# A change to a kernel

A Trainium2 kernel in raw Bass. Each change is traced through the code before it is run; then its result is given, and at the end why.

## The inputs

The reference program's inputs, by name, type and shape:

~~~text
L0_attn_hidden_states: float32 [2, 1024, 1024]
L0_attn_Wqkv: float32 [3072, 1024]
L0_attn_q_ln_w: float32 [1024]
L0_attn_q_ln_b: float32 [1024]
L0_attn_k_ln_w: float32 [1024]
L0_attn_k_ln_b: float32 [1024]
L0_attn_Wout: float32 [1024, 1024]
L0_ffn_weight_real: float32 [1024, 1024]
L0_ffn_bias: float32 [1024]
~~~

## The kernel

This version passes the check below. Parts that the changes do not touch are left out, as marked.

~~~python
from contextlib import ExitStack
import concourse.bass as bass
from concourse import mybir
F32, F16, BF16, U16 = mybir.dt.float32, mybir.dt.float16, mybir.dt.bfloat16, mybir.dt.uint16
ALU = mybir.AluOpType
ACT = mybir.ActivationFunctionType
AX = mybir.AxisListType.X
P = 128
BATCH, SEQ, DM = 2, 1024, 1024
HEADS, DH = 32, 32
TOK = BATCH * SEQ
NT = TOK // P
KT = DM // P
QT = SEQ // P
HALF = 512
LN_EPS = 1e-5
CLIP = 8.0
SX = 256.0
# ... lines 19 to 26 stand in the diff
    return 16 * j + 16
def tile_loop(eng, step):
    step(0, 0, 0, first=True)
    with eng.Fori(0, NT // 2 - 1) as it:
        step(it * 2 + 1, 1, it)
        step(it * 2 + 2, 0, it + 1)
    step(NT - 1, 1, NT // 2 - 1)
def staggered_loop(eng, step):
    for t in range(2):
        step(t, t, 0, t)
    with eng.Fori(1, NT // 2 - 1) as it:
        for p in range(2):
            step(it * 2 + p, p, it, None)
    for t in range(NT - 2, NT):
        step(t, t % 2, t // 2, t)
def build_program(nc, x, wqkv_t, wout_t, wffn_t, ffn_bias, q_w, q_b, k_w, k_b,
# ... lines 43 to 56 stand in the diff
            return arena[:, at:at + n // 2].bitcast(F16)
        at = 0
        idh = f16(at, P); at += P // 2
        idb = arena[:, at:at + P // 2].bitcast(BF16); at += P // 2
        mnat = arena[:, at:at + P // 2].bitcast(BF16); at += P // 2
        mtr = arena[:, at:at + P // 2].bitcast(BF16); at += P // 2
        ones = f32(at, P); at += P
        START = at
        at = START
# ... lines 66 to 72 stand in the diff
        u = [f32(at + s * DM, DM) for s in range(2)]; at += 2 * DM
        split_at = at
        xh = [f16(split_at + s * DM, DM) for s in range(2)]
# ... lines 76 to 78 left out
        turn_at = at
        fb = [f32(turn_at + s * DM, DM) for s in range(2)]
        xb = [f32(turn_at + (2 + s) * DM, DM) for s in range(2)]
        tbuf = [f16(turn_at + s * DM, 2 * DM).rearrange("p (j t) -> p j t", j=HEADS // 2)
                for s in range(2)]; at += 4 * DM
        vst_at = at
        alpha = f32(vst_at, DM)
# ... lines 86 to 133 stand in the diff
        def bank16(b):
            return ps[:, b, :].bitcast(F16)
        def sem(name):
            return ctx.enter_context(nc.semaphore(name))
        const_ld = sem("const_ld")
        bc_ld = sem("bc_ld")
        x_ld = [sem(f"x_ld{s}") for s in range(2)]
        w_ld = [sem(f"w_ld{s}") for s in range(2)]
# ... lines 142 to 153 stand in the diff
        ones_set = sem("ones_set")
        alpha_set = sem("alpha_set")
        nb_part = sem("nb_part")
        w_hi = sem("w_hi")
        w_lo = sem("w_lo")
        abs_used = sem("abs_used")
        bn_part = sem("bn_part")
        stats = sem("stats")
        ve_done = sem("ve_done")
        pow_done = sem("pow_done")
        rstd_done = sem("rstd_done")
        xn_done = sem("xn_done")
        xh_done = sem("xh_done")
        xl_done = sem("xl_done")
        xt_done = sem("xt_done")
        xth_out = sem("xth_out")
        xtl_out = sem("xtl_out")
        xb_done = sem("xb_done")
        base_done = sem("base_done")
        mm_done = sem("mm_done")
        mm_out = sem("mm_out")
        uw_done = sem("uw_done")
        u_done = sem("u_done")
        hi_done = sem("hi_done")
        lo_done = sem("lo_done")
        qt_done = sem("qt_done")
        qt_out = sem("qt_out")
        vh_done = sem("vh_done")
        vl_done = sem("vl_done")
        ones_v = sem("ones_v")
        nat_done = sem("nat_done")
        nat_out = sem("nat_out")
        negm_done = sem("negm_done")
        st_done = sem("st_done")
        exp_done = sem("exp_done")
# ... lines 189 to 198 stand in the diff
        oth_out = sem("oth_out")
        otl_out = sem("otl_out")
        c_done = sem("c_done")
        c_out = sem("c_out")
        w_src = [wffn_t, wqkv_t[:, 0:DM], wqkv_t[:, DM:2 * DM], wqkv_t[:, 2 * DM:3 * DM], wout_t]
        F, Q, K, V, WO = range(5)
        LNQ = {Q: "q", K: "k"}
        STEPS = 2 * HEADS
        NAT = [[(0, 0, P, 0), (1, 0, 2 * P, P)], [(2, 0, 3 * P, 0)], [(3, 0, 4 * P, 0)]]
# ... lines 208 to 214 stand in the diff
        block = ctx.enter_context(nc.Block())
        @block.sync
        def _(sp):
# ... lines 218 to 224 left out
            def load_w(blk, t, p, j):
                sp.wait_ge(w_hi, slot_free(t + NT * blk))
                sp.wait_ge(w_lo, slot_free(t + NT * blk))
                sp.dma_start(stage[p], w_src[blk][bass.ds(j * P, P), p * HALF:(p + 1) * HALF])\
                  .then_inc(w_ld[p], 16)
# ... lines 230 to 250 left out
                store_base(NT - 2 + p, p)
            for blk in (K, V):
# ... lines 253 to 279 stand in the diff
                sp.dma_start(ks[s][DH:2 * DH], hk[0:DH]).then_inc(head_ld[s], 16)
                sp.dma_start(ks[s][2 * DH:4 * DH], hk).then_inc(head_ld[s], 16)
                sp.dma_start(ks[s][0:4], ex).then_inc(head_ld[s], 16)
                sp.dma_start(qs[s][DH:3 * DH], hq).then_inc(head_ld[s], 16)
# ... lines 284 to 317 stand in the diff
                  .then_inc(base_ld[p], 16)
# ... lines 319 to 328 stand in the diff
                store_out(NT - 2 + p, p)
            for p in range(2):
# ... lines 331 to 337 stand in the diff
                nc.gpsimd.memset(col, value).then_inc(setup, 1)
            pool.wait_ge(setup, 5)
            def variance_plus(g, p, eps):
                pool.wait_ge(stats, ready(g))
                nc.gpsimd.tensor_tensor(var_eps[p], mv[p][:, 1:2], eps, ALU.add).then_inc(ve_done, 1)
# ... lines 343 to 360 left out
            for blk in (Q, K):
                def qk_step(t, p, j, first=False):
# ... lines 363 to 367 left out
                    nc.gpsimd.tensor_tensor(qhl[p][:, :, 1, :],
                                            u[p].rearrange("p (h d) -> p h d", h=HEADS),
                                            qhl[p][:, :, 0, :], ALU.subtract).then_inc(lo_done, 1)
                tile_loop(pool, qk_step)
            for s in range(2):
                pool.wait_ge(base_st[s], stored(NT // 2))
            for s in range(2):
# ... lines 375 to 394 stand in the diff
                dst = wsl[blk % 2][:, bass.ds(j, 1), 0, p * HALF:(p + 1) * HALF]\
                    .rearrange("p o n -> p (o n)")
                if blk == F:
                    nc.scalar.activation(dst, stage[p], ACT.Sign).then_inc(w_hi, 1)
# ... lines 399 to 454 left out
            def v_step(t, p, j, first=False):
                split_hi(WO, t, p, j)
                if first:
                    turn_out(k_scr, 2 * NT - 1, NT - 1, 1, NT - 1)
                act.wait_ge(mm_out, ready(t + NT * V))
                act.wait_ge(v_st[p], stored(j))
# ... lines 461 to 498 stand in the diff
                nc.scalar.activation(ot[p][:, :, 0, :],
                                     bank16(4 + 2 * p).rearrange("p (k t) -> p k t", k=KT),
                                     ACT.Copy).then_inc(oth_out, 1)
# ... lines 502 to 517 stand in the diff
            def split_lo(blk, t, p, j):
                g = t + NT * blk
                dve.wait_ge(w_hi, ready(g))
# ... lines 521 to 583 left out
            for blk in (Q, K):
                def qk_step(t, p, j, first=False):
# ... lines 586 to 591 left out
                    dve.wait_ge(lo_done, slot_free(q))
                    nc.vector.scalar_tensor_tensor(u[p], xc[p], mv[p][:, 0:1], w, ALU.subtract, ALU.mult)\
                      .then_inc(uw_done, 1)
                    dve.wait_ge(uw_done, q + 1)
# ... lines 596 to 602 stand in the diff
                dve.wait_ge(vh_done, ready(t))
                nc.vector.scalar_tensor_tensor(vst[p][:, :, DH:2 * DH],
# ... lines 605 to 669 stand in the diff
                for r in range(4):
# ... lines 671 to 681 stand in the diff
                dve.wait_ge(out_st[p], stored(j))
                nc.vector.scalar_tensor_tensor(outc[p], banks(2 * p, 2), 1.0 / (SX * SW), basec[p],
                                               ALU.mult, ALU.add).then_inc(c_out, 1)
            def ot_low(t, p):
                dve.wait_ge(ott_done, ready(t))
                dve.wait_ge(c_done, slot_free(t))
                nc.vector.tensor_copy(ot[p][:, :, 1, :],
                                      bank16(5 + 2 * p).rearrange("p (k t) -> p k t", k=KT))\
                  .then_inc(otl_out, 1)
# ... lines 691 to 701 stand in the diff
                c_out_step(NT - 2 + p, p, NT // 2 - 1)
        @block.tensor
# ... lines 704 to 710 stand in the diff
            for j in range(KT):
                for p in range(2):
                    pe.wait_ge(w_lo, ready(2 * j + p))
# ... lines 714 to 716 left out
            def turn_x(t, p):
                pe.wait_ge(xl_done, ready(t))
                pe.wait_ge(xth_out, slot_free(t))
                pe.wait_ge(xtl_out, slot_free(t))
                for c, part in enumerate((xh[p], xl[p])):
                    for k in range(KT):
# ... lines 723 to 729 stand in the diff
                        for c in range(2):
                            ins = nc.tensor.matmul(dst[c], lhs(k, a),
# ... lines 732 to 745 stand in the diff
                    pe.wait_ge(xth_out, ready(t - 1))
                    pe.wait_ge(xtl_out, ready(t - 1))
# ... lines 748 to 753 left out
            def turn_qk(q, p):
                pe.wait_ge(lo_done, ready(q))
                pe.wait_ge(qt_out, slot_free(q))
                for m in range(HEADS // 2):
                    src = qhl[p][:, 2 * m:2 * m + 2, :, :].rearrange("p h s d -> p (h s d)")
# ... lines 759 to 777 stand in the diff
                    if diagonal:
                        ins = nc.tensor.matmul(dst[:, width - P:width], idb, mnat, start=False, stop=True)
                ins.then_inc(nat_done, 1)
# ... lines 781 to 852 stand in the diff
            b_step((0, STEPS - 2), last=True)
            b_step((0, STEPS - 1), last=True, final=True)
            for i in range(QT):
                with_v((0, STEPS - 1), i)
            def turn_o(t, p):
# ... lines 858 to 860 left out
                for c, part in enumerate((oh[p], ol[p])):
                    for k in range(KT):
                        ins = nc.tensor.transpose(bank16(4 + 2 * p + c)[:, k * P:(k + 1) * P],
                                                  part[:, k * P:(k + 1) * P], idh)
                ins.then_inc(ott_done, 1)
            def out_product(t, p):
                pe.wait_ge(oth_out, ready(t))
                pe.wait_ge(otl_out, ready(t))
# ... lines 869 to 883 stand in the diff
def _constants():
    import numpy as np
    eye = np.eye(P)
    later = np.arange(P)[None, :] > np.arange(P)[:, None]
    nat = np.where(later, -1e30, 0.0)
# ... lines 889 to 924 left out
~~~

## The check

Each version is built for the chip and then run in the instruction-level simulator with its race detector on. The run must end, and the outputs must be finite and agree with the reference within bounds. A version can fail by a data race, a semaphore race, a deadlock, NaN or inf, wrong values, a read of memory that it has not written, or a refusal by the build. The simulator fills memory that was never written with NaN and refuses most reads of bytes that still belong to an earlier tile.

## Change 1, to the kernel above

~~~diff
--- before.py
+++ after.py
@@ -19,8 +19,8 @@
 SW = 256.0
 VW = 2 * DH + 1
 RING = 2
-def ready(n):
-    return n + 1 + RING
+def ready(n, ring=RING):
+    return n + 1 + ring
 def slot_free(n):
     return n + 1
 def stored(j):
@@ -43,14 +43,14 @@
                   ident_h, ident_b, mask_nat, mask_tr, q_extra, k_extra, out):
     q_scr = nc.dram_tensor("q_scr", [HEADS, 2 * DH, TOK], F16, kind="Internal").ap()
     k_scr = nc.dram_tensor("k_scr", [HEADS, 2 * DH, TOK], F16, kind="Internal").ap()
+    raw_scr = nc.dram_tensor("raw_scr", [NT, P, HEADS, VW], F32, kind="Internal").ap()
     v_scr = nc.dram_tensor("v_scr", [NT, P, HEADS * VW], F16, kind="Internal").ap()
     base_scr = nc.dram_tensor("base_scr", [NT, P, DM], F32, kind="Internal").ap()
-    wo_scr = nc.dram_tensor("wo_scr", [P, KT * 2 * DM], F16, kind="Internal").ap()
     ctx = ExitStack()
     with ctx:
-        WORDS = 52992
+        WORDS = 52864
         arena = ctx.enter_context(nc.sbuf_tensor("arena", [P, WORDS], F32))
-        small = ctx.enter_context(nc.sbuf_tensor("small", [P, 128], F32))
+        small = ctx.enter_context(nc.sbuf_tensor("small", [P, 288], F32))
         def f32(at, n):
             return arena[:, at:at + n]
         def f16(at, n):
@@ -66,7 +66,6 @@
         xnt = f16(at, KT * 2 * TOK).rearrange("p (k s t) -> p k s t", k=KT, s=2); at += KT * TOK
         wsl = [f16(at + s * KT * DM, KT * 2 * DM).rearrange("p (k s n) -> p k s n", k=KT, s=2)
                for s in range(2)]; at += 2 * KT * DM
-        wo_part = f16(START + KT * TOK, KT * 2 * DM)
         stage = [f32(at + s * HALF, HALF) for s in range(2)]; at += 2 * HALF
         absw = [f32(at + s * HALF, HALF) for s in range(2)]; at += 2 * HALF
         xc = [f32(at + s * DM, DM) for s in range(2)]; at += 2 * DM
@@ -86,48 +85,55 @@
         bias = f32(vst_at + DM, DM)
         vst = [f16(vst_at + s * HEADS * VW // 2, HEADS * VW).rearrange("p (h c) -> p h c", h=HEADS)
                for s in range(2)]; at += HEADS * VW
+        ln_at = at
         ln_w = {"q": f32(at, DM), "k": f32(at + DM, DM)}; at += 2 * DM
         ln_b = {"q": f32(at, DM), "k": f32(at + DM, DM)}; at += 2 * DM
         assert at <= WORDS, at
-        at = START
-        vall = f16(at, NT * HEADS * VW).rearrange("p (t h c) -> p t h c", t=NT, h=HEADS)
-        vflat = f16(at, NT * HEADS * VW).rearrange("p (t n) -> p t n", t=NT); at += NT * HEADS * VW // 2
-        o_at = at
-        oall = f32(at, NT * DM).rearrange("p (t n) -> p t n", t=NT); at += NT * DM
+        XNT_AT, W0_AT, W1_AT = START, START + KT * TOK, START + KT * TOK + KT * DM
+        VTILE = HEADS * VW // 2
         PCOLS = sum(SEQ - P * t for t in range(QT))
         OFF = [sum(SEQ - P * s for s in range(t)) for t in range(QT)]
-        p_at = at
-        p32 = [f32(at + s * PCOLS, PCOLS) for s in range(2)]; at += 2 * PCOLS
+        PWORDS = PCOLS + PCOLS // 2
+        v_at = [XNT_AT + t * VTILE for t in range(QT)]
+        p_at = [XNT_AT + QT * VTILE, W1_AT]
+        assert p_at[0] + PWORDS <= W0_AT and PWORDS <= KT * DM
+        low_at = W1_AT + KT * DM
+        v_at += [low_at + t * VTILE for t in range(QT - 1)] + [ln_at]
+        assert low_at + (QT - 1) * VTILE <= turn_at
+        vtile = [f16(v, HEADS * VW).rearrange("p (h c) -> p h c", h=HEADS) for v in v_at]
+        p32 = [f32(v, PCOLS) for v in p_at]
         ph = [v.bitcast(BF16)[:, 1:2 * PCOLS:2] for v in p32]
-        pl = [f16(at + s * PCOLS // 2, PCOLS) for s in range(2)]; at += PCOLS
+        pl = [f16(v + PCOLS, PCOLS) for v in p_at]
         STACKS = 4
-        qs = [f16(at + s * SEQ // 2, SEQ) for s in range(STACKS)]; at += STACKS * SEQ // 2
-        ks = [f16(at + s * SEQ // 2, SEQ) for s in range(STACKS)]; at += STACKS * SEQ // 2
-        osum = [f32(at + s * 4 * DH, 4 * DH).rearrange("p (i d) -> p i d", i=4) for s in range(2)]
-        at += 8 * DH
-        negm = [f16(at + s * 8, 16) for s in range(2)]; at += 16
-        rrow = [f16(at + s * P // 2, P) for s in range(2)]; at += P
-        assert at <= WORDS, at
-        at = START
-        wo_flat = f16(at, KT * 2 * DM)
-        wo = wo_flat.rearrange("p (k s n) -> p k s n", k=KT, s=2)
-        at = p_at
+        qs = [f16(turn_at + s * SEQ // 2, SEQ) for s in range(STACKS)]
+        ks = [f16(turn_at + (STACKS + s) * SEQ // 2, SEQ) for s in range(STACKS)]
+        raw = [f32(ln_at + VTILE + s * 4 * VW, 4 * VW) for s in range(2)]
+        assert VTILE + 8 * VW <= 4 * DM
+        at = XNT_AT
+        rawc = [f32(at + s * HEADS * VW, HEADS * VW).rearrange("p (h c) -> p h c", h=HEADS)
+                for s in range(2)]; at += 2 * HEADS * VW
+        oc = [f32(at + s * DM, DM) for s in range(2)]; at += 2 * DM
         oh = [f16(at + s * DM, DM) for s in range(2)]
         ol = [f16(at + s * DM + DM // 2, DM) for s in range(2)]; at += 2 * DM
+        assert at <= p_at[0]
+        at = p_at[0]
         ot = [f16(at + s * DM, 2 * DM).rearrange("p (k s t) -> p k s t", k=KT, s=2) for s in range(2)]
         at += 2 * DM
         basec = [f32(at + s * DM, DM) for s in range(2)]; at += 2 * DM
         outc = [f32(at + s * DM, DM) for s in range(2)]; at += 2 * DM
-        assert at <= WORDS, at
+        assert at <= W0_AT
+        wo = wsl[0]
         bst = [small[:, 12 * s:12 * s + 12] for s in range(2)]
         mv = [small[:, 24 + 2 * s:26 + 2 * s] for s in range(2)]
         var_eps = [small[:, 28 + s:29 + s] for s in range(2)]
         rs = [small[:, 30 + s:31 + s] for s in range(2)]
         nb = [small[:, 32 + s:33 + s] for s in range(2)]
-        recd = [small[:, 36 + 4 * s:40 + 4 * s] for s in range(2)]
         expo, eps_x, eps_qk, plus_sx, minus_sx = (small[:, c:c + 1] for c in range(44, 49))
         plain = [small[:, 49 + s:50 + s] for s in range(2)]
         minus = [small[:, 51 + s:52 + s] for s in range(2)]
+        negm = [small[:, 56 + 8 * s:64 + 8 * s].bitcast(F16) for s in range(2)]
+        rrow = [small[:, 72 + P // 2 * s:72 + P // 2 * (s + 1)].bitcast(F16) for s in range(2)]
+        recc = [small[:, 200 + HEADS * s:200 + HEADS * (s + 1)] for s in range(2)]
         ps = ctx.enter_context(nc.psum_tensor("ps", [P, 8, HALF], F32))
         def banks(b, n):
             return ps[:, b:b + n, :].rearrange("p b n -> p (b n)")
@@ -142,12 +148,12 @@
         base_st = [sem(f"base_st{s}") for s in range(2)]
         t_st = [sem(f"t_st{s}") for s in range(2)]
         v_st = [sem(f"v_st{s}") for s in range(2)]
-        wo_st = sem("wo_st")
-        v_ld = sem("v_ld")
+        v_ld = [sem(f"v_ld{b}") for b in range(BATCH)]
         head_ld = [sem(f"head_ld{s}") for s in range(STACKS)]
         extra_ld = sem("extra_ld")
         r_ld = [sem(f"r_ld{s}") for s in range(2)]
-        wo_ld = sem("wo_ld")
+        raw_st = [sem(f"raw_st{s}") for s in range(2)]
+        raw_ld = [sem(f"raw_ld{s}") for s in range(2)]
         base_ld = [sem(f"base_ld{s}") for s in range(2)]
         out_st = [sem(f"out_st{s}") for s in range(2)]
         setup = sem("setup")
@@ -189,10 +195,10 @@
         plp_done = sem("plp_done")
         plv_done = sem("plv_done")
         pv_done = sem("pv_done")
-        ocopy = sem("ocopy")
-        rec_done = sem("rec_done")
-        o_out = sem("o_out")
-        o_sum = sem("o_sum")
+        raw_out = sem("raw_out")
+        recc_done = sem("recc_done")
+        osum_done = sem("osum_done")
+        o_done = sem("o_done")
         oh_done = sem("oh_done")
         ol_done = sem("ol_done")
         ott_done = sem("ott_done")
@@ -208,7 +214,16 @@
         for i in range(4, QT):
             NAT += [[(i, 0, HALF, 0)], [(i, HALF, P * (i + 1) - HALF, 0)]]
         NB = len(NAT) + 1
-        assert NB % 2 == 0
+        SC = []
+        for t in range(QT):
+            SC += [(t, max(q0, P * t), q0 + HALF - max(q0, P * t))
+                   for q0 in range(P * t // HALF * HALF, SEQ, HALF)]
+        NS = len(SC)
+        LAST_SC = [max(c for c, x in enumerate(SC) if x[0] == t) for t in range(QT)]
+        RB = 3
+        NATB, SCB, PVB = (4, 5, 6), (7, 0, 1), (2, 3)
+        assert NB % RB == 0 and NS % RB == 0
+        POOL_T, DVE_T = (0, 1, 2, 4), (3, 5, 6, 7)
         SCALE = float(DH) ** -0.5
         def step_no(n, per_step=1, more=0):
             return n[0] * (4 * per_step) + (n[1] * per_step + more)
@@ -253,27 +268,14 @@
                 with sp.Fori(0, NT // 2) as j:
                     for p in range(2):
                         load_w(blk, j * 2 + p, p, j)
-            def v_step(t, p, j, first=False):
-                load_w(WO, t, p, j)
-                if not first:
-                    store_v(t - 1, 1 - p)
             def store_v(t, p):
                 sp.wait_ge(vl_done, ready(t))
                 sp.dma_start(v_scr[bass.ds(t, 1), :, :].rearrange("o p n -> p (o n)"),
                              vst[p].rearrange("p h c -> p (h c)")).then_inc(v_st[p], 16)
-            tile_loop(sp, v_step)
-            store_v(NT - 1, 1)
-            sp.wait_ge(w_lo, ready(NT * 5 - 1))
-            sp.dma_start(wo_scr, wo_part).then_inc(wo_st, 16)
-            for s in range(2):
-                sp.wait_ge(v_st[s], stored(NT // 2))
-                sp.wait_ge(t_st[s], stored(NT))
-            sp.wait_ge(wo_st, 16)
-            sp.wait_ge(mm_done, NT * 4)
             def load_head(n):
                 s, b, h = n[1] % STACKS, n[1] % 2, n[0] * 2 + n[1] // 2
                 toks = slice(b * SEQ, (b + 1) * SEQ)
-                sp.wait_ge(st_done, step_no(n, QT, QT))
+                sp.wait_ge(st_done, step_no(n, NS, NS))
                 hq = q_scr[bass.ds(h, 1), :, toks].rearrange("o r t -> (o r) t")
                 hk = k_scr[bass.ds(h, 1), :, toks].rearrange("o r t -> (o r) t")
                 ex = k_extra[bass.ds(h, 1), :, :].rearrange("o r t -> (o r) t")
@@ -284,34 +286,69 @@
                 sp.dma_start(qs[s][3 * DH:4 * DH], hq[0:DH]).then_inc(head_ld[s], 16)
                 sp.dma_start(qs[s][0:1], q_extra[0:1]).then_inc(head_ld[s], 16)
             def load_row(n):
-                sp.wait_ge(nat_out, step_no(n, NB, ready(NB - 1)))
-                sp.dma_start(qs[n[1] % STACKS][0:1, :],
-                             rrow[n[1] % 2][0:QT, :])\
+                sp.wait_ge(nat_out, step_no(n, NB, ready(NB - 1, RB)))
+                sp.dma_start(qs[n[1] % STACKS][0:1, :], rrow[n[1] % 2][0:QT, :])\
                   .then_inc(r_ld[n[1] % 2], 16)
+            def store_raw(n, half):
+                b, h = n[1] % 2, n[0] * 2 + n[1] // 2
+                tile = b * QT + 4 * half
+                sp.wait_ge(raw_out, step_no(n, 2, ready(half)))
+                sp.dma_start(raw_scr[tile:tile + 4, :, bass.ds(h, 1), :]
+                             .rearrange("i p o c -> p i (o c)"),
+                             raw[half].rearrange("p (i c) -> p i c", c=VW)).then_inc(raw_st[half], 16)
+            def load_v(t, n):
+                sp.dma_start(f16(v_at[t], n * HEADS * VW).rearrange("p (t c) -> p t c", t=n),
+                             v_scr[t:t + n].rearrange("t p c -> p t c")).then_inc(v_ld[t // QT], 16)
+            for t in range(2):
+                load_w(WO, t, t, 0)
+            for s in range(2):
+                sp.wait_ge(t_st[s], stored(NT))
             for s in range(STACKS):
                 sp.dma_start(ks[s][0:DH], q_extra).then_inc(extra_ld, 16)
                 sp.dma_start(qs[s][0:DH], q_extra).then_inc(extra_ld, 16)
             sp.wait_ge(extra_ld, 16 * 2 * STACKS)
-            for r in range(2):
+            for r in range(STACKS):
                 load_head((0, r))
-            for t0 in range(0, NT, 4):
-                sp.dma_start(vflat[:, t0:t0 + 4, :], v_scr[t0:t0 + 4].rearrange("t p n -> p t n"))\
-                  .then_inc(v_ld, 16)
-            for r in range(2, 4):
-                load_head((0, r))
+            store_v(0, 0)
+            with sp.Fori(1, NT // 2) as j:
+                for p in range(2):
+                    load_w(WO, j * 2 + p, p, j)
+                    store_v(j * 2 + p - 1, 1 - p)
             load_row((0, 0))
+            store_v(NT - 1, 1)
+            sp.wait_ge(mm_done, NT * 4)
+            load_v(0, 4)
+            load_v(4, 4)
             load_row((0, 1))
-            with sp.Fori(0, STEPS // 4 - 1) as i:
+            sp.wait_ge(w_lo, ready(NT * 5 - 1))
+            sp.wait_ge(vl_done, ready(NT - 1))
+            for s in range(2):
+                sp.wait_ge(v_st[s], stored(NT // 2))
+            load_v(QT, 4)
+            load_v(QT + 4, 3)
+            load_v(NT - 1, 1)
+            def four_steps(i, first=False):
                 for r in range(4):
                     load_head((i, 4 + r))
+                    if not first or r:
+                        store_raw((i, r - 1), 1)
                     load_row((i, 2 + r))
-            load_row((0, STEPS - 2))
-            load_row((0, STEPS - 1))
-            sp.wait_ge(pv_done, 2 * STEPS + 4)
-            for c in range(2):
-                n = KT * DM
-                sp.dma_start(wo_flat[:, c * n:(c + 1) * n], wo_scr[:, c * n:(c + 1) * n])\
-                  .then_inc(wo_ld, 16)
+                    store_raw((i, r), 0)
+            four_steps(0, first=True)
+            with sp.Fori(1, STEPS // 4 - 1) as i:
+                four_steps(i)
+            for n in range(STEPS - 4, STEPS - 1):
+                store_raw((0, n - 1), 1)
+                if n < STEPS - 2:
+                    load_row((0, n + 2))
+                store_raw((0, n), 0)
+            store_raw((0, STEPS - 2), 1)
+            def load_tile(t, p):
+                sp.wait_ge(osum_done, slot_free(t))
+                sp.wait_ge(recc_done, slot_free(t))
+                sp.dma_start(rawc[p].rearrange("p h c -> p (h c)"),
+                             raw_scr[bass.ds(t, 1), :, :, :].rearrange("o p h c -> p (o h c)"))\
+                  .then_inc(raw_ld[p], 16)
             def load_base(t, p):
                 sp.wait_ge(c_out, slot_free(t))
                 sp.dma_start(basec[p], base_scr[bass.ds(t, 1), :, :].rearrange("o p n -> p (o n)"))\
@@ -319,10 +356,20 @@
             def store_out(t, p):
                 sp.wait_ge(c_out, ready(t))
                 sp.dma_start(out[bass.ds(t * P, P), :], outc[p]).then_inc(out_st[p], 16)
-            load_base(0, 0)
-            load_base(1, 1)
+            sp.wait_ge(pv_done, 2 * (STEPS - 1) + 4)
+            for half in range(2):
+                sp.wait_ge(raw_st[half], stored(STEPS - 1))
+            for t in range(2):
+                load_tile(t, t)
+            for half in range(2):
+                store_raw((0, STEPS - 1), half)
+            for t in range(2):
+                load_base(t, t)
+            for half in range(2):
+                sp.wait_ge(raw_st[half], stored(STEPS))
             with sp.Fori(1, NT // 2) as j:
                 for p in range(2):
+                    load_tile(j * 2 + p, p)
                     load_base(j * 2 + p, p)
                     store_out((j - 1) * 2 + p, p)
             for p in range(2):
@@ -331,7 +378,7 @@
                 sp.wait_ge(out_st[p], stored(NT // 2))
         @block.gpsimd
         def _(pool):
-            for s in (rstd_done, xb_done, lo_done, plp_done):
+            for s in (rstd_done, xb_done, lo_done, o_done):
                 pool.sem_inc(s, RING)
             for col, value in ((expo, -0.5), (eps_x, LN_EPS), (eps_qk, LN_EPS * (SX * SW) ** 2),
                                (plus_sx, SX), (minus_sx, -SX)):
@@ -375,20 +422,28 @@
                 nc.gpsimd.memset(vst[s][:, :, 2 * DH:VW], 1.0).then_inc(ones_v, 1)
             def low_parts(n):
                 p = n[1] % 2
-                for t in range(4):
-                    pool.wait_ge(exp_done, step_no(n, QT, ready(t)))
+                for t in POOL_T:
+                    pool.wait_ge(exp_done, step_no(n, NS, ready(LAST_SC[t], RB)))
                     cols = slice(OFF[t], OFF[t] + SEQ - P * t)
                     nc.gpsimd.tensor_tensor(pl[p][:, cols], p32[p][:, cols], ph[p][:, cols],
                                             ALU.subtract).then_inc(plp_done, 1)
             with pool.Fori(0, STEPS // 4) as i:
                 for r in range(4):
                     low_parts((i, r))
+            def c_step(t, p, j, first=False):
+                pool.wait_ge(osum_done, ready(t))
+                pool.wait_ge(recc_done, ready(t))
+                o = oc[p].rearrange("p (h d) -> p h d", h=HEADS)
+                nc.gpsimd.tensor_tensor(o, o, recc[p].rearrange("p (h o) -> p h o", o=1)
+                                        .broadcast_to([P, HEADS, DH]), ALU.mult).then_inc(o_done, 1)
+            tile_loop(pool, c_step)
         @block.scalar
         def _(act):
-            for s in (w_hi, xn_done, xh_done, xth_out, hi_done, qt_out, vh_done, exp_done,
-                      ocopy, oh_done, oth_out):
+            for s in (w_hi, xn_done, xh_done, xth_out, hi_done, qt_out, vh_done, raw_out,
+                      oh_done, oth_out):
                 act.sem_inc(s, RING)
-            for s in (*t_st, *v_st):
+            act.sem_inc(exp_done, RB)
+            for s in (*t_st, *v_st, *raw_st):
                 act.sem_inc(s, 16)
             def split_hi(blk, t, p, j):
                 act.wait_ge(w_ld[p], j * 16 + (16 * KT * blk + 16))
@@ -461,38 +516,38 @@
                 nc.scalar.activation(vst[p][:, :, 0:DH], xc[p].rearrange("p (h d) -> p h d", h=HEADS),
                                      ACT.Copy, scale=1.0 / SW).then_inc(vh_done, 1)
             tile_loop(act, v_step)
-            act.wait_ge(extra_ld, 16 * 2 * STACKS)
-            def exps(n, t):
+            def exps(n, c):
                 p = n[1] % 2
-                act.wait_ge(st_done, step_no(n, QT, t + 1 + STACKS * QT))
-                if t == 0:
+                t, q0, w = SC[c]
+                act.wait_ge(st_done, step_no(n, NS, c + 1 + STACKS * NS))
+                if c == 0:
                     act.wait_ge(pv_done, step_no(n, 2, 2))
-                first = P * t if t < 4 else P * t - HALF
-                src = banks(2 + 2 * (t % 2), 2 if t < 4 else 1)
-                w = SEQ - P * t
-                nc.scalar.activation(p32[p][:, OFF[t]:OFF[t] + w], src[:, first:first + w], ACT.Exp,
-                                     scale=SCALE).then_inc(exp_done, 1)
-            def low_columns(n, half):
+                at = OFF[t] + q0 - P * t
+                nc.scalar.activation(p32[p][:, at:at + w], ps[:, SCB[c % RB], q0 % HALF:q0 % HALF + w],
+                                     ACT.Exp, scale=SCALE).then_inc(exp_done, 1)
+            def raw_copy(n, half):
                 act.wait_ge(pv_done, step_no(n, 2, half + 5))
-                act.wait_ge(o_out, step_no(n, 2, slot_free(half)))
-                nc.scalar.activation(osum[half], ps[:, 6 + half, 0:4 * VW]
-                                     .rearrange("p (i c) -> p i c", c=VW)[:, :, DH:2 * DH], ACT.Copy)\
-                  .then_inc(ocopy, 1)
-            def b_step(n, first=False):
-                for t in range(QT):
-                    exps(n, t)
-                    if not first and t in (5, 7):
-                        low_columns((n[0], n[1] - 1), (t - 5) // 2)
+                act.wait_ge(raw_st[half], step_no(n, 16, 16))
+                nc.scalar.activation(raw[half], ps[:, PVB[half], 0:4 * VW], ACT.Copy)\
+                  .then_inc(raw_out, 1)
+            def b_step(n, first=False, second=False):
+                for c in range(NS):
+                    exps(n, c)
+                    if c == 1 and not (first or second):
+                        raw_copy((n[0], n[1] - 2), 1)
+                    if c == 8 and not first:
+                        raw_copy((n[0], n[1] - 1), 0)
+            act.wait_ge(mm_done, NT * 4)
             b_step((0, 0), first=True)
-            b_step((0, 1))
+            b_step((0, 1), second=True)
             with act.Fori(0, STEPS // 4 - 1) as i:
                 for r in range(4):
                     b_step((i, 2 + r))
             b_step((0, STEPS - 2))
             b_step((0, STEPS - 1))
+            raw_copy((0, STEPS - 2), 1)
             for half in range(2):
-                low_columns((0, STEPS - 1), half)
-            act.wait_ge(o_out, ready(2 * STEPS - 1))
+                raw_copy((0, STEPS - 1), half)
             def ot_high(t, p):
                 act.wait_ge(ott_done, ready(t))
                 act.wait_ge(c_done, slot_free(t))
@@ -502,16 +557,17 @@
             def c_step(t, p, j, edge):
                 if edge != 0:
                     ot_high(t - 1, 1 - p)
+                act.wait_ge(o_done, ready(t))
                 act.wait_ge(ott_done, slot_free(t))
-                nc.scalar.activation(oh[p], oall[:, bass.ds(t, 1), :].rearrange("p o n -> p (o n)"),
-                                     ACT.Copy).then_inc(oh_done, 1)
+                nc.scalar.activation(oh[p], oc[p], ACT.Copy).then_inc(oh_done, 1)
             staggered_loop(act, c_step)
             ot_high(NT - 1, 1)
         @block.vector
         def _(dve):
-            for s in (w_lo, stats, xl_done, xtl_out, base_done, mm_out, u_done, vl_done, nat_out,
-                      o_out, ol_done, otl_out, c_out):
+            for s in (w_lo, stats, xl_done, xtl_out, base_done, mm_out, u_done, vl_done,
+                      recc_done, osum_done, ol_done, otl_out, c_out):
                 dve.sem_inc(s, RING)
+            dve.sem_inc(nat_out, RB)
             for s in (*base_st, *out_st, *r_ld):
                 dve.sem_inc(s, 16)
             nc.vector.memset(ones, 1.0).then_inc(ones_set, 1)
@@ -596,7 +652,33 @@
                     nc.vector.scalar_tensor_tensor(u[p], u[p], rs[p], b, ALU.mult, ALU.add)\
                       .then_inc(u_done, 1)
                 tile_loop(dve, qk_step)
-            def v_step(t, p, j, first=False):
+            def maxima(n, c):
+                p = n[1] % 2
+                dve.wait_ge(nat_done, step_no(n, NB, c + 1))
+                for i, key, width, col in NAT[c]:
+                    at = i if key == 0 else i + 4
+                    ins = nc.vector.tensor_reduce(negm[p][:, at:at + 1],
+                                                  ps[:, NATB[c % RB], col:col + width],
+                                                  AX, ALU.max, negate=True)
+                ins.then_inc(nat_out, 1)
+                if c == len(NAT) - 1:
+                    dve.wait_ge(nat_out, step_no(n, NB, ready(c, RB)))
+                    nc.vector.tensor_tensor(negm[p][:, 4:8], negm[p][:, 4:8], negm[p][:, 8:12],
+                                            ALU.min).then_inc(negm_done, 1)
+            def row_out(n):
+                p = n[1] % 2
+                dve.wait_ge(nat_done, step_no(n, NB, NB))
+                dve.wait_ge(r_ld[p], n[0] * 32 + stored(n[1] // 2))
+                nc.vector.tensor_copy(rrow[p][0:QT, :], bank16(NATB[(NB - 1) % RB])[0:QT, 0:P])\
+                  .then_inc(nat_out, 1)
+            def v_step(t, p, j, edge):
+                if edge == NT - 2:
+                    for c in range(len(NAT)):
+                        maxima((0, 0), c)
+                if edge == NT - 1:
+                    row_out((0, 0))
+                    for c in range(len(NAT)):
+                        maxima((0, 1), c)
                 dve.wait_ge(vh_done, slot_free(t))
                 clipped(t + NT * V, p)
                 split_lo(WO, t, p, j)
@@ -605,65 +687,24 @@
                                                xc[p].rearrange("p (h d) -> p h d", h=HEADS),
                                                1.0 / SW, vst[p][:, :, 0:DH], ALU.mult, ALU.subtract)\
                   .then_inc(vl_done, 1)
-            tile_loop(dve, v_step)
-            dve.wait_ge(extra_ld, 16 * 2 * STACKS)
-            def maxima(n, c):
-                p = n[1] % 2
-                dve.wait_ge(nat_done, step_no(n, NB, c + 1))
-                for i, key, width, col in NAT[c]:
-                    at = i if key == 0 else i + 4
-                    ins = nc.vector.tensor_reduce(negm[p][:, at:at + 1], ps[:, c % 2, col:col + width],
-                                                  AX, ALU.max, negate=True)
-                ins.then_inc(nat_out, 1)
-                if c == len(NAT) - 1:
-                    dve.wait_ge(nat_out, step_no(n, NB, ready(c)))
-                    nc.vector.tensor_tensor(negm[p][:, 4:8], negm[p][:, 4:8], negm[p][:, 8:12],
-                                            ALU.min).then_inc(negm_done, 1)
-            def row_out(n):
-                p = n[1] % 2
-                dve.wait_ge(nat_done, step_no(n, NB, NB))
-                dve.wait_ge(r_ld[p], n[0] * 32 + stored(n[1] // 2))
-                nc.vector.tensor_copy(rrow[p][0:QT, :], bank16((NB - 1) % 2)[0:QT, 0:P])\
-                  .then_inc(nat_out, 1)
+            staggered_loop(dve, v_step)
             def low_part(n, t):
                 p = n[1] % 2
-                dve.wait_ge(exp_done, step_no(n, QT, ready(t)))
+                dve.wait_ge(exp_done, step_no(n, NS, ready(LAST_SC[t], RB)))
                 cols = slice(OFF[t], OFF[t] + SEQ - P * t)
                 nc.vector.tensor_tensor(pl[p][:, cols], p32[p][:, cols], ph[p][:, cols], ALU.subtract)\
                   .then_inc(plv_done, 1)
-            def normalize(n, half):
-                b, h = n[1] % 2, n[0] * 2 + n[1] // 2
-                src = ps[:, 6 + half, 0:4 * VW].rearrange("p (i c) -> p i c", c=VW)
-                dve.wait_ge(o_out, step_no(n, 2, slot_free(half)))
-                dve.wait_ge(ocopy, step_no(n, 2, ready(half)))
-                nc.vector.reciprocal(recd[half], src[:, :, 2 * DH:VW].rearrange("p i c -> p (i c)"))\
-                  .then_inc(rec_done, 1)
-                nc.vector.tensor_tensor(osum[half], src[:, :, 0:DH], osum[half], ALU.add)\
-                  .then_inc(o_sum, 1)
-                dve.wait_ge(rec_done, step_no(n, 2, half + 1))
-                dve.wait_ge(o_sum, step_no(n, 2, half + 1))
-                tile = b * QT + 4 * half
-                dst = oall[:, tile:tile + 4, bass.ds(h * DH, DH)]
-                nc.vector.tensor_tensor(dst, osum[half],
-                                        recd[half].rearrange("p (i o) -> p i o", o=1)
-                                        .broadcast_to([P, 4, DH]), ALU.mult).then_inc(o_out, 1)
             def b_step(n, first=False, last=False, final=False):
-                nxt, prv = (n[0], n[1] + 2), (n[0], n[1] - 1)
                 if not first:
-                    for t in range(4, QT):
-                        low_part(prv, t)
+                    for t in DVE_T[1:]:
+                        low_part((n[0], n[1] - 1), t)
                 if not final:
                     row_out((n[0], n[1] + 1))
                 for c in range(len(NAT)):
                     if not last:
-                        maxima(nxt, c)
-                    if not first and c in (7, 10):
-                        normalize(prv, c // 10)
-            for r in range(2):
-                for c in range(len(NAT)):
-                    maxima((0, r), c)
-                if r == 0:
-                    row_out((0, 0))
+                        maxima((n[0], n[1] + 2), c)
+                    if c == 8:
+                        low_part(n, DVE_T[0])
             b_step((0, 0), first=True)
             b_step((0, 1))
             with dve.Fori(0, STEPS // 4 - 1) as i:
@@ -671,11 +712,17 @@
                     b_step((i, 2 + r))
             b_step((0, STEPS - 2), last=True)
             b_step((0, STEPS - 1), last=True, final=True)
-            for t in range(4, QT):
+            for t in DVE_T[1:]:
                 low_part((0, STEPS - 1), t)
-            for half in range(2):
-                normalize((0, STEPS - 1), half)
-            dve.wait_ge(o_out, ready(2 * STEPS - 1))
+            def sums(t, p, j):
+                dve.wait_ge(raw_ld[p], j * 16 + 16)
+                dve.wait_ge(o_done, slot_free(t))
+                nc.vector.reciprocal(recc[p], rawc[p][:, :, 2 * DH:VW].rearrange("p h c -> p (h c)"))\
+                  .then_inc(recc_done, 1)
+                dve.wait_ge(ol_done, slot_free(t))
+                nc.vector.tensor_tensor(oc[p].rearrange("p (h d) -> p h d", h=HEADS),
+                                        rawc[p][:, :, 0:DH], rawc[p][:, :, DH:2 * DH], ALU.add)\
+                  .then_inc(osum_done, 1)
             def c_out_step(t, p, j):
                 dve.wait_ge(c_done, ready(t))
                 dve.wait_ge(base_ld[p], j * 16 + 16)
@@ -691,11 +738,13 @@
             def c_step(t, p, j, edge):
                 if edge != 0:
                     ot_low(t - 1, 1 - p)
+                if edge != NT - 1:
+                    sums(t + 1, 1 - p, j + p)
                 dve.wait_ge(oh_done, ready(t))
-                nc.vector.tensor_tensor(ol[p], oall[:, bass.ds(t, 1), :].rearrange("p o n -> p (o n)"),
-                                        oh[p], ALU.subtract).then_inc(ol_done, 1)
+                nc.vector.tensor_tensor(ol[p], oc[p], oh[p], ALU.subtract).then_inc(ol_done, 1)
                 if edge not in (0, 1):
                     c_out_step(t - 2, p, j - 1)
+            sums(0, 0, 0)
             staggered_loop(dve, c_step)
             ot_low(NT - 1, 1)
             for p in range(2):
@@ -704,7 +753,7 @@
         def _(pe):
             for s in (abs_used, xt_done, qt_done, ott_done, c_done):
                 pe.sem_inc(s, RING)
-            pe.sem_inc(st_done, STACKS * QT)
+            pe.sem_inc(st_done, STACKS * NS)
             pe.sem_inc(pv_done, 4)
             pe.wait_ge(ones_set, 1)
             pe.wait_ge(w_lo, ready(0))
@@ -723,7 +772,7 @@
                         ins = nc.tensor.transpose(bank16(4 + 2 * p + c)[:, k * P:(k + 1) * P],
                                                   part[:, k * P:(k + 1) * P], idh)
                 ins.then_inc(xt_done, 1)
-            def product(dst, lhs, wparts, passes):
+            def product(dst, lhs, wparts, passes, between=None):
                 order = [(a, b) for a in range(2) for b in range(2) if (a, b) in passes]
                 for k in range(KT):
                     for a, b in order:
@@ -732,14 +781,16 @@
                                                    wparts[:, k, b, c * HALF:(c + 1) * HALF],
                                                    start=(k == 0 and (a, b) == order[0]),
                                                    stop=(k == KT - 1 and (a, b) == order[-1]))
+                    if between and k < KT - 1:
+                        between(k)
                 return ins
             THREE = ((0, 0), (0, 1), (1, 0))
             TWO = ((0, 0), (1, 0))
-            def block_product(blk, t, p):
+            def block_product(blk, t, p, between=None):
                 pe.wait_ge(mm_out, slot_free(t + NT * blk))
                 product([ps[:, 2 * p + c, :] for c in range(2)],
                         lambda k, a: xnt[:, k, a, bass.ds(t * P, P)],
-                        wsl[blk % 2], TWO if blk == F else THREE).then_inc(mm_done, 1)
+                        wsl[blk % 2], TWO if blk == F else THREE, between).then_inc(mm_done, 1)
             def f_step(t, p, j, first=False):
                 turn_x(t, p)
                 if not first:
@@ -759,19 +810,18 @@
                     ins = nc.tensor.transpose(bank16(4 + 2 * p + m // 8)[:, (m % 8) * P:(m % 8 + 1) * P],
                                               src, idh)
                 ins.then_inc(qt_done, 1)
-            for blk in (Q, K, V):
+            for blk in (Q, K):
                 pe.wait_ge(w_lo, ready(NT * (blk + 1) - 1))
                 def step(t, p, j, first=False):
                     block_product(blk, t, p)
-                    if blk == V and not first or blk == Q and first:
-                        return
-                    turn_qk(t + (NT * (blk - 1) - 1), 1 - p)
+                    if blk == K or not first:
+                        turn_qk(t + (NT * (blk - 1) - 1), 1 - p)
                 tile_loop(pe, step)
             def nat(n, c):
                 s = n[1] % STACKS
                 pe.wait_ge(nat_out, step_no(n, NB, slot_free(c)))
                 for i, key, width, col in NAT[c]:
-                    dst = ps[:, c % 2, col:col + width]
+                    dst = ps[:, NATB[c % RB], col:col + width]
                     diagonal = key + width == P * (i + 1)
                     ins = nc.tensor.matmul(dst, qs[s][:, i * P:(i + 1) * P], ks[s][:, key:key + width],
                                            start=True, stop=not diagonal)
@@ -781,72 +831,79 @@
             def row(n):
                 pe.wait_ge(negm_done, step_no(n) + 1)
                 pe.wait_ge(nat_out, step_no(n, NB, slot_free(NB - 1)))
-                nc.tensor.transpose(bank16((NB - 1) % 2)[0:QT, 0:P], negm[n[1] % 2][:, 0:QT], idh)\
+                nc.tensor.transpose(bank16(NATB[(NB - 1) % RB])[0:QT, 0:P], negm[n[1] % 2][:, 0:QT], idh)\
                   .then_inc(nat_done, 1)
-            def scores(n, t):
+            def head_loaded(n):
+                pe.wait_ge(head_ld[n[1] % STACKS], n[0] * (16 * 6) + (n[1] // STACKS + 1) * 16 * 6)
+            pe.wait_ge(w_lo, ready(NT * (V + 1) - 1))
+            NAT_BESIDE = [[c for c in range(len(NAT)) if c * (KT - 1) // len(NAT) == k]
+                          for k in range(KT)]
+            def v_step(t, p, j, edge):
+                if edge not in (NT - 2, NT - 1):
+                    block_product(V, t, p)
+                    if edge == 0:
+                        turn_qk(2 * NT - 1, 1)
+                    return
+                r = edge - (NT - 2)
+                if r == 0:
+                    pe.wait_ge(extra_ld, 16 * 2 * STACKS)
+                    pe.wait_ge(qt_out, ready(NT * 2 - 1))
+                head_loaded((0, r))
+                def between(k):
+                    if k == 0 and r == 1:
+                        row((0, 0))
+                    for c in NAT_BESIDE[k]:
+                        nat((0, r), c)
+                block_product(V, t, p, between)
+            staggered_loop(pe, v_step)
+            def scores(n, c):
                 s = n[1] % STACKS
-                pe.wait_ge(exp_done, step_no(n, QT, slot_free(t)))
-                dst = banks(2 + 2 * (t % 2), 2)
-                base = 0 if t < 4 else HALF
-                lhs = ks[s][:, t * P:(t + 1) * P]
-                for q0 in range(P * t // HALF * HALF, SEQ, HALF):
-                    lo = max(q0, P * t)
-                    ins = nc.tensor.matmul(dst[:, lo - base:q0 + HALF - base], lhs, qs[s][:, lo:q0 + HALF],
-                                           start=True, stop=(lo != P * t))
-                    if lo == P * t:
-                        ins = nc.tensor.matmul(dst[:, lo - base:lo + P - base], idb, mtr,
-                                               start=False, stop=True)
+                t, q0, w = SC[c]
+                pe.wait_ge(exp_done, step_no(n, NS, slot_free(c)))
+                dst = ps[:, SCB[c % RB], q0 % HALF:q0 % HALF + w]
+                diagonal = q0 == P * t
+                ins = nc.tensor.matmul(dst, ks[s][:, t * P:(t + 1) * P], qs[s][:, q0:q0 + w],
+                                       start=True, stop=not diagonal)
+                if diagonal:
+                    ins = nc.tensor.matmul(dst[:, 0:P], idb, mtr, start=False, stop=True)
                 ins.then_inc(st_done, 1)
             def with_v(n, i):
                 p, b, h = n[1] % 2, n[1] % 2, n[0] * 2 + n[1] // 2
                 half = i // 4
-                if i == 0:
-                    pe.wait_ge(plp_done, step_no(n, 4, ready(3)))
-                if i >= 4:
-                    pe.wait_ge(plv_done, step_no(n, 4, i - 3))
+                for low_done, tiles in ((plp_done, POOL_T), (plv_done, DVE_T)):
+                    if i in tiles:
+                        pe.wait_ge(low_done, step_no(n, 4, tiles.index(i) + 1))
                 if i % 4 == 0:
-                    pe.wait_ge(o_out, step_no(n, 2, slot_free(half)))
-                dst = ps[:, 6 + half, (i % 4) * VW:(i % 4 + 1) * VW]
+                    pe.wait_ge(raw_out, step_no(n, 2, slot_free(half)))
+                dst = ps[:, PVB[half], (i % 4) * VW:(i % 4 + 1) * VW]
                 for t in range(i + 1):
                     at = OFF[t] + P * (i - t)
-                    rhs = vall[:, b * QT + t, bass.ds(h, 1), :].rearrange("p o c -> p (o c)")
+                    rhs = vtile[b * QT + t][:, bass.ds(h, 1), :].rearrange("p o c -> p (o c)")
                     for part in (ph[p], pl[p]):
                         ins = nc.tensor.matmul(dst, part[:, at:at + P], rhs,
                                                start=(t == 0 and part is ph[p]),
                                                stop=(t == i and part is pl[p]))
                 if i % 4 == 3:
                     ins.then_inc(pv_done, 1)
-            def head_loaded(n):
-                pe.wait_ge(head_ld[n[1] % STACKS], n[0] * (16 * 6) + (n[1] // STACKS + 1) * 16 * 6)
-            NAT_AT = {1: (0, 1), 2: (2, 3), 3: (4, 5), 4: (6,), 5: (7, 8), 6: (9,), 7: (10,)}
-            PV_AT = {3: (0, 1), 4: (2, 3), 5: (4,), 6: (5, 6), 7: (7,)}
+            PV_AFTER = {2: 0, 3: 1, 4: 2, 5: 3, 7: 4, 8: 5, 9: 6, 11: 7}
             def b_step(n, first=False, last=False, final=False):
                 nxt, prv = (n[0], n[1] + 2), (n[0], n[1] - 1)
                 pe.wait_ge(r_ld[n[1] % 2], n[0] * 32 + stored(n[1] // 2 + 1))
-                if not last:
-                    head_loaded(nxt)
-                for t in range(QT):
-                    scores(n, t)
-                    if t == 0 and not final:
+                for c in range(NS):
+                    scores(n, c)
+                    if c == 1 and not final:
                         row((n[0], n[1] + 1))
-                    if not last:
-                        for c in NAT_AT.get(t, ()):
-                            nat(nxt, c)
-                    if not first:
-                        for i in PV_AT.get(t, ()):
-                            with_v(prv, i)
-            pe.wait_ge(extra_ld, 16 * 2 * STACKS)
+                    if c >= 1 and not last:
+                        if c == 1:
+                            head_loaded(nxt)
+                        nat(nxt, c - 1)
+                    if c in PV_AFTER and not first:
+                        with_v(prv, PV_AFTER[c])
             pe.wait_ge(mm_out, ready(NT * 4 - 1))
-            pe.wait_ge(qt_out, ready(NT * 2 - 1))
-            for r in range(2):
-                head_loaded((0, r))
-                for c in range(len(NAT)):
-                    nat((0, r), c)
-                if r == 0:
-                    row((0, 0))
-            pe.wait_ge(v_ld, 16 * 4)
             b_step((0, 0), first=True)
+            pe.wait_ge(v_ld[0], 16 * 2)
             b_step((0, 1))
+            pe.wait_ge(v_ld[1], 16 * 3)
             with pe.Fori(0, STEPS // 4 - 1) as i:
                 for r in range(4):
                     b_step((i, 2 + r))
@@ -869,15 +926,15 @@
                 pe.wait_ge(c_out, slot_free(t))
                 product([ps[:, 2 * p + c, :] for c in range(2)], lambda k, a: ot[p][:, k, a, :],
                         wo, THREE).then_inc(c_done, 1)
-            def c_step(t, p, j, first=False):
+            def c_step(t, p, j, edge):
                 turn_o(t, p)
-                if not first:
+                if edge == 1:
+                    pe.wait_ge(raw_out, ready(2 * STEPS - 1))
+                if edge != 0:
                     out_product(t - 1, 1 - p)
-            pe.wait_ge(exp_done, ready(QT * STEPS - 1))
-            pe.wait_ge(nat_out, ready(NB * STEPS - 1))
-            pe.wait_ge(o_out, ready(2 * STEPS - 1))
-            pe.wait_ge(wo_ld, 32)
-            tile_loop(pe, c_step)
+            pe.wait_ge(exp_done, ready(NS * STEPS - 1, RB))
+            pe.wait_ge(nat_out, ready(NB * STEPS - 1, RB))
+            staggered_loop(pe, c_step)
             out_product(NT - 1, 1)
 _INS = ["L0_attn_hidden_states", "L0_attn_Wqkv", "L0_attn_Wout", "L0_ffn_weight_real", "L0_ffn_bias",
         "L0_attn_q_ln_w", "L0_attn_q_ln_b", "L0_attn_k_ln_w", "L0_attn_k_ln_b"]
~~~

### Trace

1. Hunks in order.
- `ready` gains a `ring` argument.
- `raw_scr` (DRAM) is added and `wo_scr` dropped. WORDS goes to 52864 and `small` to 288.
- The phase-B layout is moved: V tiles over xnt, the stage area and ln; P buffers over xnt and wsl[1]; qs/ks over `turn_at`; `raw`, `rawc`, `oc` are new; `wo = wsl[0]`.
- Semaphores: `v_ld` is split, and `raw_st`, `raw_ld`, `raw_out`, `recc_done`, `osum_done`, `o_done` are new.
- `SC`, `RB=3` and banks NATB 4-6, SCB 7,0,1, PVB 2,3 are new.
- SP: new load/store order, `store_raw`, `load_tile`.
- Pool: `POOL_T` and a final `c_step`. ACT: `raw_copy`. DVE: maxima inside V, and `sums`.
- PE: nat inside V, score chunks, new PV placement, staggered output loop.

2. Space. 52864 + 288 = 53152 words, or 212608 bytes per partition. The Trainium skill (SBUF page) gives about 208 KiB usable, 212992 bytes. It fits, by a few hundred bytes. `small`: negm 56-72, rrow 72-200, recc 200-264, none overlapping the columns up to 52.

3. Layout. START = 384. V tiles 0-7 take 384..8704 and P0 takes 8704..15616, below W0 at 16768. P1 has 6912 words in wsl[1] (8192). PCOLS = 4608. `rawc`, `oc`, `oh/ol` need 4160 + 2048 + 2048 = 8256, below 8320. These fit.

4. Does V data overwrite live xnt? `load_v(0, 4)` follows `sp.wait_ge(mm_done, NT * 4)`, after the last V product. It reads v_scr with no direct v_st wait just before it. `store_v(15)` waited vl_done of tile 15, which follows ACT's `act.wait_ge(v_st[p], stored(j))` with j = 7, so stores through tile 12 or 13 have landed. Tiles 0-7 are covered. Tiles 8-15 follow an explicit `v_st` wait, plus `w_lo` and `vl_done` for the stage and xc bytes. Closed.

5. Is the nat work inside V circular? PE step 14 needs mm_out 63, real 61, and DVE has finished tile 13. DVE step 14 runs `maxima((0, 0), c)` on PE's interleaved nat, then clips tile 14. PE step 15 needs mm_out 64, real 62, available. `row((0,0))` at k = 0 needs negm_done 1, from DVE step 14. `load_head` for four stacks precedes SP's weight loop, with st_done preset to 4·NS. No cycle. Banks 4-6 were drained by `qt_out` ready(31).

6. Ring counts. NB = 11 + 1 = 12 and NS = 12, both divisible by 3. nat((0,1),0) needs nat_out 13, real 10, which is the maxima of c = 9 on the same bank. scores(c=3) needs exp_done 4, real 1: chunk 0 left bank 7. Chunk t=5 has q0 = 640, so columns 128..512, and `at` is OFF[5]. Correct.

7. PV and raw. with_v(n,4) needs raw_out 2n+2, real 2n: both halves of n-1 are copied. ACT copies (n-2,1) at c=1 and (n-1,0) at c=8, so the increments keep order. The low parts are counted by `tiles.index(i) + 1`: plp 1,2,3,4 for i = 0,1,2,4 and plv 1..4 for 3,5,6,7, matching the issue order; the RING preset of plp_done is removed with it. exps at c=0 waits pv_done 2n+2, real 2(n-1), so a P buffer is free. Closed.

8. SP middle trip, `four_steps(i)`: load_head(4i+4+r) needs step 4i+r's scores; store_raw of the previous half 1 needs ACT's c=1; load_row(2+r) needs PE's row one step earlier. At r=0, n[1] = -1 gives h = 2i-1, b = 1, step 4i-1: right. Last trips: i=14 ends with store_raw(59,0), and the tail starts with store_raw(59,1). No gap.

9. Entry to the output phase. SP waits pv_done 2·63+4 and raw_st stored(63). Step 63 uses the b=1 V tiles and P1, so `rawc` over V tiles 0-7 and `basec` over P0 are free. `load_tile(0,0)` and `load_tile(1,1)` are issued, then raw stores 63, then load_base 0 and 1.

10. Output phase on DVE: `sums(0, 0, 0)` waits raw_ld[0] ≥ 16. c_step(0) runs `sums(1, 1, 0)`, needing raw_ld[1] ≥ 16, which tile 1 supplies. c_step(1) (edge 1) runs `sums(2, 0, 1)`, needing raw_ld[0] ≥ 32, that is load_tile(2); `if edge not in (0, 1)` skips c_out_step. c_step(2) (it = 1, p = 0, edge None) runs ot_low(1), then `sums(t + 1, 1 - p, j + p)` = sums(3, 1, 1), needing raw_ld[1] ≥ 32, and only afterwards ol(2) and c_out_step(0).

11. SP's loop at j = 1, p = 0: `load_tile(j * 2 + p, p)` loads tile 2 after osum_done 3, real 1. Next comes `load_base(2, 0)`, with `sp.wait_ge(c_out, slot_free(t))` = 3. The preset is RING = 2, so it needs one real c_out, which is c_out_step(0). Only after it and `store_out(0)` (ready(0) = 3) does p = 1 issue load_tile(3, 1).

12. Can anything else lift raw_ld[1] to 32 or c_out to 3? raw_ld is incremented only in `load_tile`, and no preset list names it: ACT presets `raw_st`, DVE presets `base_st, out_st, r_ld`. c_out is incremented only in c_out_step, and c_out_step(0) stands behind sums(3) in DVE's stream. The Trainium skill (PSUM page) calls the VectorE queue strict FIFO, so it cannot overtake. SP waits for c_out(0); DVE waits for tile 3, which SP has not issued. The wait cycle closes.

13. Do PE, ACT or Pool break it? Pool c_step(3) needs osum 3. ACT's c_step(3) needs o_done 3. PE can finish out_product(0) and out_product(1), but neither increments raw_ld or c_out. The ring stays blocked on every schedule.

14. Weighing: the layout, attention pipeline and V overlap close on their waits. The cycle between `load_base(2, 0)` and `sums(3, 1, 1)` depends on no timing and comes before any output row is stored. The forecast is that the run will stop in the output phase, with SP and DVE waiting on each other.

Verdict before the run: it deadlocks (chance of passing: 3 in 100).

### Result

The version deadlocked.

~~~text
DeadlockException: Deadlock detected!
simulate(): machine quiescent with 5 timeline(s) still parked — deadlock:
  Core 0: SP waits for DVE, DVE waits for SP.
  The program has branches, so an instruction said to be still to come may never run.
  Core 0: SP is stuck at I-7068 (FusedRegOps, just before kernel.py:354): c_out (Sem178) is 2 and must be >= 3. DVE I-2924 (TensorScalarPtr, kernel.py:730) would add 1, but comes 8 instructions after I-2905, where DVE is stuck; 5 more instructions would add to it.
  Core 0: DVE is stuck at I-2905 (EventSemaphore, just before kernel.py:720): raw_ld1 (Sem124) is 16 and must be >= 32. SP I-663 (DMACopy, kernel.py:349) would add 16, but comes 8 instructions after I-7068, where SP is stuck.
  Core 0: PL is stuck at I-988 (EventSemaphore, just before kernel.py:437): osum_done (Sem170) is 5 and must be >= 6. DVE I-2908 (TensorTensor, kernel.py:723) would add 1, but comes 2 instructions after I-2905, where DVE is stuck; 2 more instructions would add to it.
  Core 0: ACT is stuck at I-1853 (EventSemaphore, just before kernel.py:554): ott_done (Sem174) is 4 and must be >= 5. PE I-6694 (Matmult, kernel.py:920) would add 1, but comes 17 instructions after I-6676, where PE is stuck; 3 more instructions would add to it.
  Core 0: PE is stuck at I-6676 (RegisterAlu, just before kernel.py:920): ol_done (Sem173) is 4 and must be >= 5. DVE I-2912 (TensorTensor, kernel.py:744) would add 1, but comes 4 instructions after I-2905, where DVE is stuck; 3 more instructions would add to it.
~~~

## Trying a fix

Steps 10 to 12 found this fault: SP at `c_out` 2 of 3 is `load_base(2, 0)`, and DVE at `raw_ld1` 16 of 32 is `sums(3, 1, 1)`, placed ahead of `c_out_step(0)`. The repair must let that `c_out` precede `sums`.

~~~diff
--- before.py
+++ after.py
@@ -739,10 +739,10 @@
                 if edge != 0:
                     ot_low(t - 1, 1 - p)
-                if edge != NT - 1:
-                    sums(t + 1, 1 - p, j + p)
                 dve.wait_ge(oh_done, ready(t))
                 nc.vector.tensor_tensor(ol[p], oc[p], oh[p], ALU.subtract).then_inc(ol_done, 1)
                 if edge not in (0, 1):
                     c_out_step(t - 2, p, j - 1)
+                if edge != NT - 1:
+                    sums(t + 1, 1 - p, j + p)
             sums(0, 0, 0)
             staggered_loop(dve, c_step)
~~~

SP's base load t needs c_out of t-2, which DVE now gives in step t before `sums(t + 1)`. Step t needs only `sums(t)`, whose load SP issued before that base load. PE's product t-2 needs nothing from `sums(t + 1)`. Counts, slots and space stay the same. The remaining risk is a race or wrong values in the output phase or in left-out lines, which the deadlock hid. Chance of passing: 85 in 100.

The patched version passed the check.

The pass confirms that `c_out_step(t - 2, p, j - 1)` ahead of `sums` cures the cycle, and that no further fault shows in the output phase; the patched version was not run on a chip. It adds no wait. It gives up part of the lookahead: `sums(t + 1)` now stands behind `ol` of tile t and `c_out` of t - 2. The try says that the repair must let that `c_out` precede `sums`, which is too strong. SP's loop is another place: tile t + 1 could be loaded before `load_base` of tile t, since that load needs only `sums(t - 1)`.

## Why change 1 failed

The deciding rule is that SP and DVE each run their program in order, so a wait holds whatever stands after it. Before the change, the output phase read `oall` from SBUF. DVE's only wait there on a load by SP was `base_ld`, inside `c_out_step`. A chip would hang too, since the wait values are the program's own; the Trainium skill's page on debugging hangs names unsatisfiable semaphore waits as a usual cause.

The trace in hindsight. The forecast was right, and steps 10 to 12 decided it.

Step 13 has one false side fact and one that is true but is not where the engine stops. "PE can finish out_product(0) and out_product(1)": PE's `c_step` at t = 2 runs `turn_o(2)` first, which is parked on `ol_done`, so out_product(1) is never reached. "ACT's c_step(3) needs o_done 3": ACT parks earlier, in ot_high(2), on `ott_done`. Neither changes the cycle.

In step 5, a real count of 61 on `mm_out` covers V tiles 0 to 12, so PE's wait at step 14 does not show that "DVE has finished tile 13"; the absence of a cycle there does not rest on it.

The failing run reached the output phase, so no earlier deadlock occurred in steps 5 to 8. The patched version passed with the layout and attention pipeline of the change untouched, which agrees with step 14's weighing of them.

To carry over. When a consumer engine is made to work one tile ahead, check that the loading queue issues that tile before it waits on anything that stands behind the tile's use in the consumer's program, or that depends on that use through another engine. Run both loops by hand at the first trip where the presets are used up.
